# A change to a kernel

A Trainium2 kernel in Tile. Each change is traced through the code before it is run; then its result is given, and at the end why.

## The inputs

From the reference program:

~~~python
kernel_name = 'mk_sandwich_d1_jaxref_r4_4a7449'
_drawn_inputs = setup_inputs
def setup_inputs(seed: int=0):
    np.random.seed(seed)
    _w = jnp.asarray
    def _L0_attn_setup():
        import jax, jax.numpy as jnp
        import numpy as np
        import math
        HIDDEN = 512
        NUM_HEADS = 16
        HEAD_SIZE = HIDDEN // NUM_HEADS
        BATCH = 2
        SEQ = 512
        key = jax.random.key(seed)
        k_x, k_wq, k_bq, k_wo, k_bo = jax.random.split(key, 5)
        scale_in = 1.0 / math.sqrt(HIDDEN)
        return {'x': jax.random.normal(k_x, (BATCH, SEQ, HIDDEN), dtype=jnp.float32), 'Wqkv': jax.random.normal(k_wq, (HIDDEN, 3 * HIDDEN), dtype=jnp.float32) * scale_in, 'bqkv': jax.random.normal(k_bq, (3 * HIDDEN,), dtype=jnp.float32) * 0.01, 'Wo': jax.random.normal(k_wo, (HIDDEN, HIDDEN), dtype=jnp.float32) * scale_in, 'bo': jax.random.normal(k_bo, (HIDDEN,), dtype=jnp.float32) * 0.01}
    _L0_attn_in = _L0_attn_setup()
    def _L0_ffn_setup():
        import jax, jax.numpy as jnp
        import numpy as np
        ZERO_POINT = 128.0
        def _dequant(wq, scale):
            return (wq.astype(jnp.float32) - ZERO_POINT) * scale[:, None]
        key = jax.random.key(seed)
        ks = jax.random.split(key, 7)
        H, I = (512, 2048)
        B, S = (2, 512)
        hidden_state = jax.random.normal(ks[0], (B, S, H), dtype=jnp.float32)
        gate_w = jax.random.randint(ks[1], (I, H), 0, 64, dtype=jnp.int32)
        up_w = jax.random.randint(ks[2], (I, H), 0, 64, dtype=jnp.int32)
        down_w = jax.random.randint(ks[3], (H, I), 0, 64, dtype=jnp.int32)
        gate_scale = jax.random.uniform(ks[4], (I,), dtype=jnp.float32) * 0.02
        up_scale = jax.random.uniform(ks[5], (I,), dtype=jnp.float32) * 0.02
        down_scale = jax.random.uniform(ks[6], (H,), dtype=jnp.float32) * 0.02
        return {'hidden_state': hidden_state, 'gate_w': gate_w, 'gate_scale': gate_scale, 'up_w': up_w, 'up_scale': up_scale, 'down_w': down_w, 'down_scale': down_scale}
    _L0_ffn_in = _L0_ffn_setup()
    _d = {'L0_attn_x': _L0_attn_in['x'], 'L0_attn_Wqkv': _L0_attn_in['Wqkv'], 'L0_attn_bqkv': _L0_attn_in['bqkv'], 'L0_attn_Wo': _L0_attn_in['Wo'], 'L0_attn_bo': _L0_attn_in['bo'], 'L0_ffn_gate_w': _L0_ffn_in['gate_w'], 'L0_ffn_gate_scale': _L0_ffn_in['gate_scale'], 'L0_ffn_up_w': _L0_ffn_in['up_w'], 'L0_ffn_up_scale': _L0_ffn_in['up_scale'], 'L0_ffn_down_w': _L0_ffn_in['down_w'], 'L0_ffn_down_scale': _L0_ffn_in['down_scale']}
    _x0 = _d['L0_attn_x']
    _d['L0_attn_x'] = jax.random.normal(jax.random.fold_in(jax.random.key(seed), 1), (4, 1024, 512), dtype=_x0.dtype)
    del _x0
    return _d
def setup_inputs(seed=0):
    import zlib
    import numpy as np
    out = dict(_drawn_inputs(seed))
    spreads = {}
    factors = {}
    for name, (base, spread) in spreads.items():
        noise = np.random.default_rng([zlib.crc32(name.encode()), seed]).standard_normal(out[name].shape)
        drawn = base * np.exp(spread * noise) if base else spread * noise
        out[name] = jnp.asarray(drawn.astype(out[name].dtype))
    for name, factor in factors.items():
        out[name] = (out[name] * factor).astype(out[name].dtype)
    return out
~~~

## The kernel

This version passes the check below.

~~~python
import math
from contextlib import ExitStack
import concourse.bass as bass
import concourse.tile as tile
from concourse import mybir
from concourse.bass import ts
from concourse.masks import make_identity
from concourse._compat import with_exitstack
F32 = mybir.dt.float32
F32R = mybir.dt.float32r
BF16 = mybir.dt.bfloat16
I32 = mybir.dt.int32
AF = mybir.ActivationFunctionType
ALU = mybir.AluOpType
AX = mybir.AxisListType
P = 128
MASKED = -10000.0
ZERO_POINT = 128.0
EPS = 1e-5
EXACT = 4096.0 - ZERO_POINT
@with_exitstack
def tile_attn_ffn_sandwich(
    ctx: ExitStack,
    tc: tile.TileContext,
    x: bass.AP,
    wqkv: bass.AP,
    bqkv: bass.AP,
    wo: bass.AP,
    bo: bass.AP,
    gate_wt: bass.AP,
    gate_s: bass.AP,
    up_wt: bass.AP,
    up_s: bass.AP,
    down_wt: bass.AP,
    down_s: bass.AP,
    out: bass.AP,
):
    nc = tc.nc
    B, S, H = x.shape
    I = gate_wt.shape[1]
    HC = H // P
    D = 32
    HPB = P // D
    NJ = S // P
    NT = B * NJ
    IC = I // P
    GT = 4
    RSQ = 1.0 / math.sqrt(D)
    IB = 256
    pre = {}
    keep = ctx.enter_context(tc.tile_pool(name="keep", bufs=1))
    dram = ctx.enter_context(
        tc.tile_pool(name="between", bufs=1, space=bass.MemoryType.DRAM)
    )
    x2 = dram.tile([B, S, H], F32, tag="x2", name="x2")
    ident = keep.tile([P, P], F32, tag="ident", name="ident")
    make_identity(nc, ident)
    minus_half = keep.tile([P, 1], F32, tag="minus_half", name="minus_half")
    nc.gpsimd.memset(minus_half, -0.5)
    def mean_rstd(pool, tiles, name):
        n = len(tiles)
        mv = pool.tile([P, n, 2], F32, tag="mv", name=f"mv_{name}")
        for i, t in enumerate(tiles):
            st = pool.tile([P, 6], F32, tag="st", name=f"st_{name}_{i}")
            nc.vector.bn_stats(st, t)
            nc.vector.bn_aggr(mv[:, i, :], st)
        rs = pool.tile([P, n], F32, tag="rs", name=f"rs_{name}")
        nc.gpsimd.tensor_scalar_add(rs, mv[:, :, 1], EPS)
        nc.gpsimd.tensor_tensor(
            mv[:, :, 1], rs, minus_half.to_broadcast((P, n)), ALU.pow
        )
        return mv
    def normalized(dst, src, mv, i):
        nc.vector.tensor_scalar(
            dst, src, mv[:, i, 0:1], mv[:, i, 1:2], ALU.subtract, ALU.mult
        )
    with ExitStack() as actx:
        pctx = actx.enter_context(ExitStack())
        wproj = pctx.enter_context(tc.tile_pool(name="a_proj", bufs=1))
        pxn = pctx.enter_context(tc.tile_pool(name="a_xn", bufs=2))
        def right(name, bufs):
            return actx.enter_context(tc.tile_pool(name=name, bufs=bufs, side="right"))
        e1, e2, e3, p4 = right("a_e1", 1), right("a_e2", 2), right("a_e3", 3), right("a_4", 4)
        cpool = right("a_w", 1)
        p1, p2, p3 = right("a_1", 1), right("a_2", 2), right("a_3", 3)
        ppt = right("a_pt", 5)
        ps_st = actx.enter_context(
            tc.tile_pool(name="a_st", bufs=1, space=bass.MemoryType.PSUM)
        )
        ps_big = actx.enter_context(
            tc.tile_pool(name="a_big", bufs=2, space=bass.MemoryType.PSUM)
        )
        ps_acc = actx.enter_context(
            tc.tile_pool(name="a_acc", bufs=1, space=bass.MemoryType.PSUM)
        )
        wsrc = wqkv.rearrange("(c p) n -> p c n", p=P)
        w_in = {}
        def load_w(hb, parts):
            for which in parts:
                t = wproj.tile([P, HC, P], F32, tag=f"w{which}{hb}", name=f"w{which}{hb}")
                o = which * H + hb * P
                nc.scalar.dma_start(t, wsrc[:, :, o : o + P])
                w_in[which, hb] = t
        wo_sb = cpool.tile([P, HC, H], F32, tag="wo", name="wo_sb")
        b_sb = cpool.tile([P, 3 * HC], F32, tag="b_in", name="b_sb")
        bo_sb = e1.tile([P, H], F32, tag="bo", name="bo_sb")
        nc.scalar.dma_start(b_sb, bqkv)
        load_w(0, range(2))
        rest = [lambda: load_w(0, [2])]
        for hb in range(1, HC):
            rest += [lambda hb=hb, k=k: load_w(hb, [k]) for k in range(3)]
        rest += [
            lambda: nc.scalar.dma_start(wo_sb, wo.rearrange("(c p) n -> p c n", p=P)),
            lambda: nc.scalar.dma_start(bo_sb, bo.to_broadcast((P, H))),
        ]
        bq_sb = cpool.tile([P, HC], F32, tag="bq", name="bq_sb")
        nc.vector.tensor_scalar_mul(bq_sb, b_sb[:, :HC], RSQ)
        ident_bf = cpool.tile([P, P], BF16, tag="ident_bf", name="ident_bf")
        nc.vector.tensor_copy(ident_bf, ident)
        bound = cpool.tile([P, P], F32, tag="bound", name="bound")
        nc.gpsimd.memset(bound, 3.0e38)
        nc.gpsimd.affine_select(
            out=bound, in_=bound, compare_op=ALU.is_ge, fill=MASKED, base=0,
            pattern=[[-1, P]], channel_multiplier=1,
        )
        zero = cpool.tile([P, 1], F32, tag="zero", name="zero")
        nc.gpsimd.memset(zero, 0.0)
        masked = cpool.tile([P, 1], F32, tag="masked", name="masked")
        nc.gpsimd.memset(masked, MASKED)
        ones = cpool.tile([P, D], F32, tag="ones", name="ones")
        nc.gpsimd.memset(ones, 1.0)
        ones_bf = cpool.tile([P, P], BF16, tag="ones_bf", name="ones_bf")
        nc.gpsimd.memset(ones_bf, 1.0)
        sel = cpool.tile([P, P], BF16, tag="sel", name="sel")
        nc.gpsimd.memset(sel, 0.0)
        for h in range(HPB):
            nc.gpsimd.memset(sel[h * D : h * D + 3, h * D : (h + 1) * D], 1.0)
        behind = e1.tile([P, S], F32, tag="behind", name="behind")
        nc.gpsimd.iota(
            behind, pattern=[[-1, S]], base=S - 1, channel_multiplier=0,
            allow_small_or_imprecise_dtypes=True,
        )
        least = [
            cpool.tile([P, 4, HPB], F32, tag=f"least{g}", name=f"least{g}")
            for g in range(S // 512)
        ]
        for g, t in enumerate(least):
            nc.gpsimd.memset(t, -MASKED)
        nc.gpsimd.affine_select(
            out=least[-1], in_=least[-1], compare_op=ALU.is_gt, fill=3.0e38,
            base=4 * P - 1, pattern=[[-P, 4], [0, HPB]], channel_multiplier=-1,
        )
        wide = [
            cpool.tile([P, 4, HPB, D], BF16, tag=f"wide{k}", name=f"wide{k}")
            for k in range(2)
        ]
        for t in wide:
            nc.gpsimd.memset(t, 0.0)
        blocks = [
            src[r * P : (r + 1) * P, k * 512 : (k + 1) * 512]
            for src in (gate_wt, up_wt, down_wt)
            for r in range(src.shape[0] // P)
            for k in range(src.shape[1] // 512)
        ]
        fits = keep.tile([1, 1], I32, tag="fits", name="fits")
        greatest = keep.tile([P, len(blocks)], F32, tag="greatest", name="greatest")
        actx.enter_context(
            tc.manual_schedule(
                engines={
                    mybir.EngineType.PE, mybir.EngineType.Activation,
                    mybir.EngineType.DVE, mybir.EngineType.Pool, mybir.EngineType.SP,
                }
            )
        )
        G = S // 512
        steps = [(b, hb, g) for b in range(B) for hb in range(HC) for g in range(G)]
        at = {}
        n_periods = 0
        for step in steps:
            at[step] = n_periods
            n_periods += 4 * (step[2] + 1)
        LEAD = 12
        state = {}
        later = []
        def by_columns(out, pairs):
            for c, (lhsT, rhs) in enumerate(pairs):
                for k in range(P // D):
                    nc.tensor.matmul(
                        out[k * D : (k + 1) * D, :],
                        lhsT=lhsT[:, k * D : (k + 1) * D],
                        rhs=rhs,
                        start=(c == 0),
                        stop=(c == len(pairs) - 1),
                    )
        def maxima(step, jj, k, halves, alone=False):
            b, hb, g = step
            if ("nm", step) not in state:
                state["nm", step] = e3.tile(
                    [P, 2, 4, HPB], F32, tag="nm", name=f"nm_{b}_{hb}_{g}"
                )
            nm = state["nm", step]
            qT, kT = state["q", b, hb], state["k", b, hb]
            j = 4 * g + jj
            n = min((j + 1) * P - 512 * k, 512)
            for u in halves:
                pool, tag = (ps_st, "st") if alone and u else (ps_big, "big")
                sc = pool.tile(
                    [P, 2, 512], F32, tag=tag,
                    name=f"sc_{b}_{hb}_{j}_{k}_{u}",
                )
                for h in (2 * u, 2 * u + 1):
                    nc.tensor.matmul(
                        sc[:, h % 2, :n],
                        lhsT=qT[h * D : (h + 1) * D, ts(j, P)],
                        rhs=kT[h * D : (h + 1) * D, 512 * k : 512 * k + n],
                        start=True,
                        stop=True,
                    )
                if k == g:
                    nc.vector.tensor_tensor(
                        sc[:, :, n - P : n], sc[:, :, n - P : n],
                        bound.unsqueeze(1).to_broadcast((P, 2, P)), ALU.min,
                    )
                nc.vector.tensor_reduce(
                    nm[:, k, jj, 2 * u : 2 * u + 2], sc[:, :, :n], AX.X, ALU.max, negate=True
                )
        def shift_parts(step):
            g = step[2]
            nm = state["nm", step]
            m = nm[:, 0]
            if g:
                nc.vector.tensor_tensor(m, m, nm[:, 1], ALU.min)
            nc.vector.tensor_tensor(m, m, least[g], ALU.min)
            w = wide[g % 2]
            nc.vector.tensor_copy(w[:, :, :, 0], m)
            nc.vector.tensor_tensor(m, m, w[:, :, :, 0], ALU.subtract)
            nc.vector.tensor_copy(w[:, :, :, 1], m)
            nc.vector.tensor_tensor(w[:, :, :, 2], m, w[:, :, :, 1], ALU.subtract)
        def shift_rows(step):
            b, hb, g = step
            w = wide[g % 2]
            pm = ps_big.tile([P, 4, P], BF16, tag="big", name=f"pm_{b}_{hb}_{g}")
            for jj in range(4):
                nc.tensor.transpose(
                    pm[:, jj, :], w[:, jj].rearrange("p h d -> p (h d)"), ident_bf
                )
            mT = p3.tile([P, 512], BF16, tag="mT", name=f"mT_{b}_{hb}_{g}")
            nc.scalar.copy(mT, pm.rearrange("p j n -> p (j n)"))
            state["mT", step] = mT
        def masked_part(step):
            b, hb, g = step
            mT, vl = state["mT", step], state["vl", b, hb]
            pb = ps_big.tile([P, 512], F32, tag="big", name=f"pb_{b}_{hb}_{g}")
            nc.tensor.matmul(pb, lhsT=sel, rhs=mT, start=True, stop=True)
            t1 = e2.tile([P, 512], F32, tag="t1", name=f"t1_{b}_{hb}_{g}")
            nc.scalar.activation(t1, pb, AF.Exp, bias=masked)
            t2 = e2.tile([P, 512], F32, tag="t2", name=f"t2_{b}_{hb}_{g}")
            def counts():
                if g == G - 1:
                    nc.gpsimd.memset(t1[:, 511:512], 0.0)
                nc.gpsimd.tensor_tensor(t2, behind[:, ts(g, 512)], t1, ALU.mult)
            def sums():
                nc.gpsimd.tensor_tensor(t1, t1, vl[:, 512 * g + 1 : 512 * g + 513], ALU.mult)
            later.extend((counts, sums))
            state["extra", step] = t1, t2
        def weights(step, c, halves):
            b, hb, g = step
            qT, kT, mT = state["q", b, hb], state["k", b, hb], state["mT", step]
            q0 = max(c * P, 512 * g)
            n = 512 * (g + 1) - q0
            st = {}
            for u in halves:
                pool, tag = (ps_big, "big") if u and len(halves) > 1 else (ps_st, "st")
                st[u] = pool.tile([P, 2, 512], F32, tag=tag, name=f"st_{b}_{hb}_{g}_{c}_{u}")
            heads = [h for u in halves for h in (2 * u, 2 * u + 1)]
            for h in heads:
                nc.tensor.matmul(
                    st[h // 2][:, h % 2, :n],
                    lhsT=ones_bf[h * D : h * D + 3, :],
                    rhs=mT[h * D : h * D + 3, 512 - n :],
                    start=True,
                    stop=False,
                )
            for h in heads:
                nc.tensor.matmul(
                    st[h // 2][:, h % 2, :n],
                    lhsT=kT[h * D : (h + 1) * D, ts(c, P)],
                    rhs=qT[h * D : (h + 1) * D, q0 : q0 + n],
                    start=False,
                    stop=True,
                )
            for u in halves:
                pT = ppt.tile([P, 2, 512], F32, tag="pT", name=f"pT_{b}_{hb}_{g}_{c}_{u}")
                nc.scalar.activation(pT[:, :, :n], st[u][:, :, :n], AF.Exp)
                if c >= 4 * g:
                    nc.gpsimd.affine_select(
                        out=pT[:, :, :P], in_=pT[:, :, :P], compare_op=ALU.is_ge, fill=0.0,
                        base=0, pattern=[[0, 2], [1, P]], channel_multiplier=-1,
                    )
                state["pT", step, c, u] = pT
        def values(step, c):
            b, hb, g = step
            v = state["vt", b, hb]
            n = 512 * (g + 1) - max(c * P, 512 * g)
            first, last = c == 0, c == 4 * g + 3
            if first:
                for t in ("po", "pd"):
                    state[t] = ps_acc.tile([P, 512], F32, tag=t, name=f"{t}_{b}_{hb}_{g}")
            pT = [state.pop(("pT", step, c, u)) for u in range(2)]
            for t in ("po", "pd"):
                for h in range(HPB):
                    nc.tensor.matmul(
                        state[t][h * D : (h + 1) * D, 512 - n :],
                        lhsT=v[:, c, h * D : (h + 1) * D] if t == "po" else ones,
                        rhs=pT[h // 2][:, h % 2, :n],
                        start=first,
                        stop=last,
                    )
        def finish(step):
            b, hb, g = step
            if g == 0:
                state["o", b, hb] = p2.tile(
                    [P, S], F32, tag=f"o{hb}", name=f"o_{b}_{hb}"
                )
            o = state["o", b, hb]
            t1, t2 = state.pop(("extra", step))
            nc.vector.tensor_tensor(t2, state["pd"], t2, ALU.add)
            nc.vector.tensor_tensor(t1, state["po"], t1, ALU.add)
            def divide(k):
                nc.vector.reciprocal(t2[:, ts(k, P)], t2[:, ts(k, P)])
                nc.gpsimd.tensor_tensor(
                    o[:, ts(4 * g + k, P)], t1[:, ts(k, P)], t2[:, ts(k, P)], ALU.mult
                )
            for k in range(4):
                later.append(lambda k=k: divide(k))
        def ln_load(b, j):
            xr = e3.tile([P, H], F32, tag="xr", name=f"xr_{b}_{j}")
            nc.sync.dma_start(xr, x[b, j * P : (j + 1) * P, :])
            state["xr", b, j] = xr
        def ln_stats(b, j):
            state["mv", b, j] = mean_rstd(p4, [state["xr", b, j]], f"a{b}_{j}")
        def ln_norm(b, j):
            xn = e2.tile([P, H], F32, tag="xn", name=f"xn_{b}_{j}")
            normalized(xn, state.pop(("xr", b, j)), state.pop(("mv", b, j)), 0)
            state["xn", b, j] = xn
        def ln_turn(b, j):
            if j == 0:
                state["xnT", b] = pxn.tile([P, HC, S], F32, tag="xnT", name=f"xnT_{b}")
            xn = state.pop(("xn", b, j))
            pt = ps_big.tile([P, HC, P], F32, tag="big", name=f"xt_{b}_{j}")
            for c in range(HC):
                nc.tensor.transpose(pt[:, c, :], xn[:, ts(c, P)], ident)
            nc.scalar.copy(state["xnT", b][:, :, ts(j, P)], pt)
        def project(b, hb, which, q):
            xnT = state["xnT", b]
            name = "qkv"[which], b, hb
            if name not in state:
                state[name] = (p3 if which < 2 else p1).tile(
                    [P, S], F32, tag=f"in{which}", name=f"in_{b}_{hb}_{which}"
                )
            pq = ps_big.tile([P, 256], F32, tag="big", name=f"pq_{b}_{hb}_{which}_{q}")
            by_columns(pq, [(w_in[which, hb][:, c, :], xnT[:, c, ts(q, 256)]) for c in range(HC)])
            t = state[name][:, ts(q, 256)]
            if which == 0:
                nc.scalar.activation(t, pq, AF.Identity, bias=bq_sb[:, hb : hb + 1], scale=RSQ)
            else:
                bias = b_sb[:, which * HC + hb : which * HC + hb + 1]
                nc.scalar.activation(t, pq, AF.Identity, bias=bias)
        def turn_v(b, hb, half):
            if half == 0:
                state["vt", b, hb] = p2.tile([P, NJ, P], F32, tag="vt", name=f"vt_{b}_{hb}")
            vT = state["v", b, hb]
            pv = ps_big.tile([P, 4, P], F32, tag="big", name=f"pv_{b}_{hb}_{half}")
            for i in range(4):
                nc.tensor.transpose(pv[:, i, :], vT[:, ts(4 * half + i, P)], ident)
            nc.vector.tensor_copy(state["vt", b, hb][:, 4 * half : 4 * half + 4, :], pv)
        def later_v(b, hb):
            vl = e2.tile([P, S + 1], F32, tag="vl", name=f"vl_{b}_{hb}")
            state["vl", b, hb] = vl
            nc.gpsimd.memset(vl[:, S : S + 1], 0.0)
            nc.vector.tensor_tensor_scan(
                vl[:, S - 1 :: -1], state.pop(("v", b, hb))[:, ::-1],
                zero.to_broadcast((P, S)), 0.0, ALU.add, ALU.add,
            )
        def project_out(b, j, half):
            if half == 0:
                xo = e2.tile([P, H], F32, tag="xo", name=f"xo_{b}_{j}")
                nc.sync.dma_start(xo, x[b, j * P : (j + 1) * P, :])
                state["y"] = e2.tile([P, H], F32, tag="y", name=f"y_{b}_{j}"), xo
            y, xo = state["y"]
            py = ps_big.tile([P, 256], F32, tag="big", name=f"py_{b}_{j}_{half}")
            by_columns(
                py, [(state["o", b, c][:, ts(j, P)], wo_sb[:, c, ts(half, 256)]) for c in range(HC)]
            )
            nc.vector.tensor_tensor(y[:, ts(half, 256)], py, bo_sb[:, ts(half, 256)], ALU.add)
            if half == 1:
                state["ymv", b, j] = mean_rstd(p4, [y], f"o{b}_{j}"), y, xo
        def store_out(b, j):
            mv, y, xo = state.pop(("ymv", b, j))
            normalized(y, y, mv, 0)
            nc.gpsimd.tensor_tensor(xo, xo, y, ALU.add)
            nc.sync.dma_start(x2[b, j * P : (j + 1) * P, :], xo)
        def look_load(n):
            if n < len(blocks):
                state["look", n] = e2.tile([P, 512], I32, tag="look", name=f"look_{n}")
                nc.sync.dma_start(state["look", n], blocks[n])
        def look(n):
            nc.vector.tensor_reduce(
                greatest[:, n : n + 1], state.pop(("look", n)), AX.X, ALU.max,
                apply_absolute_value=True,
            )
            look_load(n + 1)
        def ffn_begin():
            pctx.close()
            pool = ctx.enter_context(tc.tile_pool(name="pre", bufs=1))
            tiles = {
                "gs": [P, IC], "us": [P, IC], "ds": [P, H], "rows": [P, GT, H],
                "hi": [P, HC, GT * P], "lo": [P, HC, GT * P],
                "g": [P, HC, IB], "u": [P, HC, IB], "d": [P, IB // P, H],
            }
            for k, shape in tiles.items():
                dtype = F32 if k in ("gs", "us", "ds", "rows") else F32R
                pre[k] = pool.tile(shape, dtype, tag=f"pre_{k}", name=f"pre_{k}")
            raw = actx.enter_context(tc.tile_pool(name="a_raw", bufs=1))
            for i in range(GT):
                nc.sync.dma_start(pre["rows"][:, i, :], x2[0, i * P : (i + 1) * P, :])
            for k, src in (
                ("g", gate_wt.rearrange("(c p) i -> p c i", p=P)[:, :, :IB]),
                ("u", up_wt.rearrange("(c p) i -> p c i", p=P)[:, :, :IB]),
                ("d", down_wt.rearrange("(k p) h -> p k h", p=P)[:, : IB // P, :]),
            ):
                state["raw", k] = raw.tile(tiles[k], I32, tag=f"raw_{k}", name=f"raw_{k}")
                nc.sync.dma_start(state["raw", k], src)
            nc.sync.dma_start(pre["gs"], gate_s)
            nc.sync.dma_start(pre["us"], up_s)
            nc.sync.dma_start(pre["ds"], down_s.to_broadcast((P, H)))
        def ffn_stage(i):
            if i < GT:
                row = pre["rows"][:, i, :]
                xn = e2.tile([P, H], F32, tag="xn", name=f"xn2_{i}")
                normalized(xn, row, mean_rstd(p4, [row], f"f{i}"), 0)
                state["xn2", i] = xn
            if i > 0:
                xn = state.pop(("xn2", i - 1))
                pt = ps_big.tile([P, HC, P], F32, tag="big", name=f"xt2_{i - 1}")
                for c in range(HC):
                    nc.tensor.transpose(pt[:, c, :], xn[:, ts(c, P)], ident)
                hi, lo = (pre[k][:, :, ts(i - 1, P)] for k in ("hi", "lo"))
                nc.scalar.copy(hi, pt)
                nc.vector.tensor_tensor(lo, pt, hi, ALU.subtract)
            if i < 3:
                k = "gud"[i]
                nc.vector.tensor_scalar_add(pre[k], state.pop(("raw", k)), -ZERO_POINT)
        def check_weights():
            pf = ps_big.tile([P, P], F32, tag="big", name="pf")
            most = p4.tile([P, 1], F32, tag="most", name="most")
            nc.vector.tensor_reduce(most, greatest, AX.X, ALU.max)
            nc.tensor.transpose(pf[:1, :], most, ident)
            top = p4.tile([1, 1], F32, tag="top", name="top")
            nc.vector.tensor_reduce(top, pf[:1, :], AX.X, ALU.max)
            nc.vector.tensor_scalar(fits, top, EXACT, None, ALU.is_le)
        FULL = 1.75
        lanes = {k: [] for k in ("qk", "v", "out")}
        whole = {k: [] for k in ("rows", "ln", "turn")}
        emitted = {}
        def put(lane, cost, due, ready, f, *args):
            lane.append((cost, due, ready, f, args))
        def count(what):
            emitted[what] = emitted.get(what, 0) + 1
        def in_piece(b, hb, which, q):
            project(b, hb, which, q)
            count(("v" if which == 2 else "qk", b, hb))
        def ln_stage(b, j):
            if j < NJ:
                ln_load(b, j)
            if 0 <= j - 1 < NJ:
                ln_stats(b, j - 1)
            if 0 <= j - 2 < NJ:
                ln_norm(b, j - 2)
            if 0 <= j - 3 < NJ:
                ln_turn(b, j - 3)
            count(("ln", b))
        def turn_piece(b, hb, half):
            turn_v(b, hb, half)
            if half:
                later_v(b, hb)
        def out_piece(b, j, half):
            if half == 0 and ("ymv", b, j - 1) in state:
                store_out(b, j - 1)
            project_out(b, j, half)
        NQ = S // 256
        for b in range(B):
            here, after = at[b, 0, 0], at[b, 0, 0] + n_periods // B
            for j in range(NJ + 3):
                put(whole["ln"], 0, here - 24, lambda p, t=here - 46: p >= t, ln_stage, b, j)
            for hb in range(HC):
                i = at[b, hb, 0]
                for q in range(NQ):
                    for which in range(2):
                        put(lanes["qk"], FULL, i - LEAD - 1,
                            lambda p, b=b, i=i: p >= i - 24 and emitted.get(("ln", b)) == NJ + 3,
                            in_piece, b, hb, which, q)
                early = 2 if (b, hb) == (B - 1, HC - 1) else 0
                for q in range(NQ):
                    put(lanes["v"], FULL, i - 4 - 2 * early,
                        lambda p, b=b, i=i - early:
                            p >= i - 11 and emitted.get(("ln", b)) == NJ + 3,
                        in_piece, b, hb, 2, q)
                for half in range(2):
                    put(whole["turn"], 0, i - 2,
                        lambda p, b=b, hb=hb, n=NQ // 2 * (half + 1):
                            emitted.get(("v", b, hb), 0) >= n,
                        turn_piece, b, hb, half)
            for j in range(NJ):
                for half in range(2):
                    due = after + (36 if b == B - 2 else 15)
                    put(lanes["out"], FULL, min(due, n_periods - 1 if j < 4 else n_periods + 9),
                        lambda p, t=after - 5 if j < 4 else after + 3: p >= t,
                        out_piece, b, j, half)
            put(lanes["out"], 0.1, due, lambda p: True, store_out, b, NJ - 1)
        def heads(of, p):
            return sorted(
                (lane[0][1], k) for k, lane in of.items() if lane and lane[0][2](p)
            )
        def piece(lane):
            cost, due, ready, f, args = lane.pop(0)
            f(*args)
            return cost
        spare = [0.0]
        def rate(p):
            may = sorted(w[:2][::-1] for lane in lanes.values() for w in lane if w[2](p))
            got = total = 0.0
            for due, cost in may:
                total += cost
                got = max(got, total / max(due + 1 - p, 1))
            return got
        def fill(p, most):
            while most > 0:
                ahead = heads(lanes, p)
                if not ahead:
                    spare[0] = min(spare[0], FULL)
                    return
                due, k = ahead[0]
                if spare[0] < lanes[k][0][0] / 2 and due > p:
                    return
                spare[0] -= piece(lanes[k])
                most -= 1
        def fill_whole(p):
            ahead = heads(whole, p)
            if ahead:
                piece(whole[ahead[0][1]])
            return bool(ahead)
        while emitted.get(("ln", 0)) != NJ + 3:
            piece(whole["ln"])
            if emitted["ln", 0] >= NJ:
                rest.pop(0)()
            turned = emitted["ln", 0] - 3
            if turned > 0 and turned % 2 == 0:
                for _ in range(2):
                    piece(lanes["qk"])
        assert emitted["qk", 0, 0] == 2 * NQ
        units = []
        for step in steps:
            g = step[2]
            units += [(step, jj, 0) for jj in range(4) if g]
            units += [(step, jj, g) for jj in (3, 2, 1, 0)]
        tiles = [(step, c) for step in steps for c in range(4 * (step[2] + 1))]
        looks = iter(range(len(blocks)))
        look_load(0)
        for p in range(-LEAD, n_periods + 1):
            unit = units[p + LEAD] if p + LEAD < len(units) else None
            now = tiles[p] if 0 <= p < n_periods else None
            before = tiles[p - 1] if p >= 1 else None
            spare[0] = max(spare[0], -FULL / 2) + rate(p)
            if rest:
                rest.pop(0)()
            for u in range(2):
                if now and (unit or u == 0):
                    weights(*now, [u] if unit else range(2))
                if unit and now:
                    maxima(*unit, [1 - u])
                elif unit and u == 0:
                    maxima(*unit, range(2), alone=True)
                if later:
                    later.pop(0)()
                if u == 0:
                    if before:
                        values(*before)
                        if before[1] == 4 * before[0][2] + 3:
                            finish(before[0])
                    if not fill_whole(p) and (not now or now[1] - 4 * now[0][2] > 1):
                        fill(p, 1)
            if unit and unit[1:] == (0, unit[0][2]):
                shift_parts(unit[0])
                put(whole["rows"], 0, p, lambda q, p=p: q > p, shift_rows, unit[0])
            if now and now[1] == 1:
                put(whole["rows"], 0, p + 1, lambda q, p=p: q > p, masked_part, now[0])
            fill(p, 9)
            if p >= 0 and p % 4 != 3:
                n = next(looks, None)
                if n is not None:
                    look(n)
            if p > at[B - 1, HC - 1, 0] - LEAD and not pre and not (lanes["qk"] or lanes["v"]):
                ffn_begin()
                for i in range(GT + 1):
                    put(whole["ln"], 0, n_periods, lambda q, t=p + 3 + i: q >= t, ffn_stage, i)
                put(whole["ln"], 0, n_periods, lambda q: True, check_weights)
        for k in ("rows", "ln", "turn"):
            assert not whole[k], (k, len(whole[k]))
        while later:
            later.pop(0)()
        assert next(looks, None) is None and pre
        while lanes["out"]:
            piece(lanes["out"])
        assert not any(lanes.values()), lanes
    def ffn(exact):
        MM = F32R if exact else F32
        with ExitStack() as fctx:
            fctx.enter_context(
                tc.manual_schedule(
                    engines={
                        mybir.EngineType.PE, mybir.EngineType.Activation,
                        mybir.EngineType.DVE, mybir.EngineType.Pool,
                    }
                )
            )
            def pool(name, bufs, **kw):
                return fctx.enter_context(
                    tc.tile_pool(name=name, bufs=bufs, reuse_waits="tile", **kw)
                )
            wpool = pool("f_w", 1)
            p1 = pool("f_1", 1)
            p3 = pool("f_3", 3)
            p2 = pool("f_2", 2)
            p4 = pool("f_4", 4)
            spool = pool("f_stage", 3)
            e1 = pool("f_e", 1)
            ps_acc = pool("f_acc", 1, space=bass.MemoryType.PSUM)
            ps_gu = pool("f_gu", 4, space=bass.MemoryType.PSUM)
            gs_sb, us_sb, ds_sb = pre["gs"], pre["us"], pre["ds"]
            gw, uw, dw = [], [], []
            gsrc = gate_wt.rearrange("(c p) i -> p c i", p=P)
            usrc = up_wt.rearrange("(c p) i -> p c i", p=P)
            dsrc = down_wt.rearrange("(k p) h -> p k h", p=P)
            def load_blocks(k):
                for blocks, what, src, shape in (
                    (gw, "g", gsrc[:, :, ts(k, IB)], [P, HC, IB]),
                    (uw, "u", usrc[:, :, ts(k, IB)], [P, HC, IB]),
                    (dw, "d", dsrc[:, ts(k, IB // P), :], [P, IB // P, H]),
                ):
                    raw = spool.tile(shape, I32, tag="raw", name=f"raw_{what}{k}")
                    nc.sync.dma_start(raw, src)
                    w = wpool.tile(shape, MM, tag=f"{what}{k}", name=f"{what}{k}")
                    nc.vector.tensor_scalar_add(w, raw, -ZERO_POINT)
                    blocks.append(w)
            rows, means, xns, normed = {}, {}, {}, {}
            def load_rows(t0):
                b, j = divmod(t0, NJ)
                t = p2.tile([P, GT, H], F32, tag="x2", name=f"x2_{t0}")
                rows[t0] = [t[:, i, :] for i in range(GT)]
                for i, row in enumerate(rows[t0]):
                    nc.sync.dma_start(row, x2[b, (j + i) * P : (j + i + 1) * P, :])
            def layernorm_means(t0, tiles):
                mv = mean_rstd(p4, [rows[t0][i] for i in tiles], f"f{t0 + tiles[0]}")
                for k, i in enumerate(tiles):
                    means[t0 + i] = mv, k
            def layernorm_tile(t0, i):
                if i == 0:
                    if exact and t0 // GT % 2 == 0:
                        normed[t0] = [pre["hi"], pre["lo"]]
                    else:
                        normed[t0] = [
                            (p1 if exact else p2).tile(
                                [P, HC, GT * P], MM, tag=f"xnT2{k}", name=f"xnT2{k}_{t0}"
                            )
                            for k in range(1 + exact)
                        ]
                xn = p2.tile([P, H], F32, tag="xn2", name=f"xn2_{t0 + i}")
                normalized(xn, rows[t0][i], *means[t0 + i])
                xns[t0 + i] = xn
            def layernorm_turn(t0, i):
                xn = xns.pop(t0 + i)
                pt = ps_gu.tile([P, HC, P], F32, tag="gu", name=f"xt2_{t0 + i}")
                for c in range(HC):
                    nc.tensor.transpose(pt[:, c, :], xn[:, ts(c, P)], ident)
                parts = [t[:, :, ts(i, P)] for t in normed[t0]]
                nc.scalar.copy(parts[0], pt)
                if exact:
                    nc.vector.tensor_tensor(parts[1], pt, parts[0], ALU.subtract)
            def gate_up(t0, i):
                pg = ps_gu.tile([P, 512], F32, tag="gu", name=f"pg_{t0}_{i}")
                pu = ps_gu.tile([P, 512], F32, tag="gu", name=f"pu_{t0}_{i}")
                xnT = normed[t0]
                for dst, w in ((pg, gw), (pu, uw)):
                    for c in range(HC):
                        for k, part in enumerate(xnT):
                            nc.tensor.matmul(
                                dst,
                                lhsT=w[i * P // IB][:, c, ts(i % (IB // P), P)],
                                rhs=part[:, c, :],
                                start=(c == 0 and k == 0),
                                stop=(c == HC - 1 and k == len(xnT) - 1),
                            )
                s = p2.tile([P, 512], F32, tag="s", name=f"s_{t0}_{i}")
                nc.scalar.activation(s, pg, AF.Silu, scale=gs_sb[:, i : i + 1])
                h = (p2 if exact else p3).tile([P, 512], F32, tag="h", name=f"h_{t0}_{i}")
                nc.vector.scalar_tensor_tensor(
                    h, pu, us_sb[:, i : i + 1], s, ALU.mult, ALU.mult
                )
                if not exact:
                    return [h]
                parts = [
                    p3.tile([P, 512], F32R, tag=f"h{k}", name=f"h{k}_{t0}_{i}")
                    for k in range(2)
                ]
                nc.scalar.copy(parts[0], h)
                nc.vector.tensor_tensor(parts[1], h, parts[0], ALU.subtract)
                return parts
            acc = {}
            def down(t0, i, h, tiles=range(GT)):
                if i == 0:
                    acc[t0] = [
                        ps_acc.tile([P, H], F32, tag=f"acc{t}", name=f"acc_{t0}_{t}")
                        for t in range(GT)
                    ]
                for t in tiles:
                    for k, part in enumerate(h):
                        nc.tensor.matmul(
                            acc[t0][t],
                            lhsT=part[:, ts(t, P)],
                            rhs=dw[i * P // IB][:, i % (IB // P), :],
                            start=(i == 0 and k == 0),
                            stop=(i == IC - 1 and k == len(h) - 1),
                        )
            def empty(t0, i):
                if i == 0:
                    out_y[t0] = e1.tile([P, GT, H], F32, tag="y2", name=f"y2_{t0}"), {}
                nc.vector.tensor_tensor(out_y[t0][0][:, i, :], acc[t0][i], ds_sb, ALU.mult)
            def measure(t0, i):
                y, mv = out_y[t0]
                mv[i] = mean_rstd(p4, [y[:, i, :]], f"y{t0 + i}")
            def store(t0, i, last=False):
                y, mv = out_y[t0]
                b, j = divmod(t0 + i, NJ)
                normalized(y[:, i, :], y[:, i, :], mv[i], 0)
                add = nc.vector if last else nc.gpsimd
                add.tensor_tensor(y[:, i, :], y[:, i, :], rows[t0][i], ALU.add)
                nc.sync.dma_start(out[b, j * P : (j + 1) * P, :], y[:, i, :])
            out_y = {}
            if exact:
                for blocks, k in (gw, "g"), (uw, "u"), (dw, "d"):
                    blocks.append(pre[k])
                rows[0] = [pre["rows"][:, i, :] for i in range(GT)]
                normed[0] = [pre["hi"], pre["lo"]]
            else:
                load_rows(0)
                layernorm_means(0, range(GT))
                for i in range(GT):
                    layernorm_tile(0, i)
                    layernorm_turn(0, i)
                load_blocks(0)
            kept = []
            for t0 in range(0, NT, GT):
                for i in range(IC):
                    kept.append((t0, i, gate_up(t0, i)))
                    if t0 == 0 and i % 2 == 0 and i < IC - 2:
                        load_blocks(i // 2 + 1)
                    was, nxt = t0 - GT, t0 + GT
                    if was >= 0 and 1 <= i <= 2:
                        for t in (2 * i - 2, 2 * i - 1):
                            measure(was, t)
                    if was >= 0 and 2 <= i <= 5:
                        store(was, i - 2)
                    if nxt < NT and i == 5:
                        load_rows(nxt)
                    if nxt < NT and i == 7:
                        layernorm_means(nxt, range(GT))
                    if nxt < NT and 0 <= i - 9 < GT:
                        layernorm_turn(nxt, i - 9)
                    if nxt < NT and 0 <= i - 8 < GT:
                        layernorm_tile(nxt, i - 8)
                    if len(kept) > 1 and (nxt < NT or i < IC - 2):
                        done = kept.pop(0)
                        down(*done)
                        if done[1] == IC - 1:
                            for t in range(GT):
                                empty(done[0], t)
            t0 = NT - GT
            for t in range(GT + 1):
                if t < GT:
                    for step in kept[:-1]:
                        down(*step, [t])
                if t > 0:
                    down(*kept[-1], [t - 1])
                    if t > 1:
                        empty(t0, t - 2)
                        measure(t0, t - 2)
                    if t > 2:
                        store(t0, t - 3)
            empty(t0, GT - 1)
            measure(t0, GT - 1)
            store(t0, GT - 2)
            store(t0, GT - 1, last=True)
    all_fit = nc.values_load(fits, min_val=0, max_val=1)
    with tc.If(all_fit == 1) as branch:
        ffn(True)
    with branch.Else():
        ffn(False)
def kernel(**inputs):
    import numpy as np
    import concourse.bacc as bacc
    from concourse.bass_utils import run_bass_kernel_spmd
    a = {k: np.asarray(v) for k, v in inputs.items()}
    x = a["L0_attn_x"]
    columns = lambda v: np.ascontiguousarray(v.reshape(-1, P).T)
    row = lambda v: np.ascontiguousarray(v.reshape(1, -1))
    given = {
        "x": x,
        "wqkv": a["L0_attn_Wqkv"],
        "bqkv": columns(a["L0_attn_bqkv"]),
        "wo": a["L0_attn_Wo"],
        "bo": row(a["L0_attn_bo"]),
        "gate_wt": np.ascontiguousarray(a["L0_ffn_gate_w"].T),
        "gate_s": columns(a["L0_ffn_gate_scale"]),
        "up_wt": np.ascontiguousarray(a["L0_ffn_up_w"].T),
        "up_s": columns(a["L0_ffn_up_scale"]),
        "down_wt": np.ascontiguousarray(a["L0_ffn_down_w"].T),
        "down_s": row(a["L0_ffn_down_scale"]),
    }
    nc = bacc.Bacc("TRN2", target_bir_lowering=False, num_devices=1)
    arrays, args = {}, []
    for name, v in given.items():
        v = np.ascontiguousarray(v)
        arrays[f"in_{name}"] = v
        args.append(
            nc.dram_tensor(f"in_{name}", v.shape, mybir.dt.from_np(v.dtype), kind="ExternalInput").ap()
        )
    args.append(nc.dram_tensor("out_0", x.shape, F32, kind="ExternalOutput").ap())
    with tile.TileContext(nc) as tc:
        tile_attn_ffn_sandwich(tc, *args)
    r = run_bass_kernel_spmd(nc, [arrays], core_ids=[0])
    return r.results[0]["out_0"]
~~~

## The check

Each version is built for the chip and then run in the instruction-level simulator with its race detector on. The run must end, and the outputs must be finite and agree with the reference within bounds. A version can fail by a data race, a semaphore race, a deadlock, NaN or inf, wrong values, a read of memory that it has not written, or a refusal by the build. The simulator fills memory that was never written with NaN and refuses most reads of bytes that still belong to an earlier tile. Tile gives a tile its slot at its first write; tiles of one tag take their slots in the order in which the code first writes them, while other ready work may be reordered; a deadlock over slots is found when the kernel is built. The race detector takes semaphore waits and drains, with what follows from them, as order. Queue order serves between TensorE's matmuls and transposes, except in the row-tile case below; on another engine it does not order a compute instruction's write after an earlier compute instruction's read, whatever the distance. It also counts as data races, when nothing orders them, two engines on one PSUM bank and 32-partition quadrant, reads included; two matmuls from different row tiles of one tiling mode into one bank and quadrant; and two Pool instructions in which different Q7 cores both read or both write the same 16 partitions, the cores being counted from each operand's start partition. A wait on an engine's compute instruction covers its earlier compute instructions. Most reads of SBUF or PSUM bytes last written under another tensor's name are refused, padding included.

## Change 1, to the kernel above

~~~diff
--- before.py
+++ after.py
@@ -74,6 +74,12 @@
         nc.vector.tensor_scalar(
             dst, src, mv[:, i, 0:1], mv[:, i, 1:2], ALU.subtract, ALU.mult
         )
+    def weight_blocks(k):
+        return (
+            gate_wt.rearrange("(c p) i -> p c i", p=P)[:, :, ts(k, IB)],
+            up_wt.rearrange("(c p) i -> p c i", p=P)[:, :, ts(k, IB)],
+            down_wt.rearrange("(k p) h -> p k h", p=P)[:, ts(k, IB // P), :],
+        )
     with ExitStack() as actx:
         pctx = actx.enter_context(ExitStack())
         wproj = pctx.enter_context(tc.tile_pool(name="a_proj", bufs=1))
@@ -386,7 +392,7 @@
             if half == 0:
                 xo = e2.tile([P, H], F32, tag="xo", name=f"xo_{b}_{j}")
                 nc.sync.dma_start(xo, x[b, j * P : (j + 1) * P, :])
-                state["y"] = e2.tile([P, H], F32, tag="y", name=f"y_{b}_{j}"), xo
+                state["y"] = e3.tile([P, H], F32, tag="y", name=f"y_{b}_{j}"), xo
             y, xo = state["y"]
             py = ps_big.tile([P, 256], F32, tag="big", name=f"py_{b}_{j}_{half}")
             by_columns(
@@ -394,6 +400,8 @@
             )
             nc.vector.tensor_tensor(y[:, ts(half, 256)], py, bo_sb[:, ts(half, 256)], ALU.add)
             if half == 1:
+                if ("ymv", b, j - 1) in state:
+                    store_out(b, j - 1)
                 state["ymv", b, j] = mean_rstd(p4, [y], f"o{b}_{j}"), y, xo
         def store_out(b, j):
             mv, y, xo = state.pop(("ymv", b, j))
@@ -410,6 +418,16 @@
                 apply_absolute_value=True,
             )
             look_load(n + 1)
+        def load_raw(k):
+            raw = [
+                pre["stage"].tile(shape, I32, tag="raw", name=f"raw_{what}{k}")
+                for what, shape in (
+                    ("g", [P, HC, IB]), ("u", [P, HC, IB]), ("d", [P, IB // P, H])
+                )
+            ]
+            for t, src in zip(raw, weight_blocks(k)):
+                nc.sync.dma_start(t, src)
+            return raw
         def ffn_begin():
             pctx.close()
             pool = ctx.enter_context(tc.tile_pool(name="pre", bufs=1))
@@ -421,25 +439,16 @@
             for k, shape in tiles.items():
                 dtype = F32 if k in ("gs", "us", "ds", "rows") else F32R
                 pre[k] = pool.tile(shape, dtype, tag=f"pre_{k}", name=f"pre_{k}")
-            raw = actx.enter_context(tc.tile_pool(name="a_raw", bufs=1))
+            pre["stage"] = ctx.enter_context(
+                tc.tile_pool(name="f_stage", bufs=3, reuse_waits="tile")
+            )
             for i in range(GT):
                 nc.sync.dma_start(pre["rows"][:, i, :], x2[0, i * P : (i + 1) * P, :])
-            for k, src in (
-                ("g", gate_wt.rearrange("(c p) i -> p c i", p=P)[:, :, :IB]),
-                ("u", up_wt.rearrange("(c p) i -> p c i", p=P)[:, :, :IB]),
-                ("d", down_wt.rearrange("(k p) h -> p k h", p=P)[:, : IB // P, :]),
-            ):
-                state["raw", k] = raw.tile(tiles[k], I32, tag=f"raw_{k}", name=f"raw_{k}")
-                nc.sync.dma_start(state["raw", k], src)
+            pre["raw"] = load_raw(0)
             nc.sync.dma_start(pre["gs"], gate_s)
             nc.sync.dma_start(pre["us"], up_s)
             nc.sync.dma_start(pre["ds"], down_s.to_broadcast((P, H)))
         def ffn_stage(i):
-            if i < GT:
-                row = pre["rows"][:, i, :]
-                xn = e2.tile([P, H], F32, tag="xn", name=f"xn2_{i}")
-                normalized(xn, row, mean_rstd(p4, [row], f"f{i}"), 0)
-                state["xn2", i] = xn
             if i > 0:
                 xn = state.pop(("xn2", i - 1))
                 pt = ps_big.tile([P, HC, P], F32, tag="big", name=f"xt2_{i - 1}")
@@ -448,9 +457,16 @@
                 hi, lo = (pre[k][:, :, ts(i - 1, P)] for k in ("hi", "lo"))
                 nc.scalar.copy(hi, pt)
                 nc.vector.tensor_tensor(lo, pt, hi, ALU.subtract)
+            if i < GT:
+                row = pre["rows"][:, i, :]
+                xn = e2.tile([P, H], F32, tag="xn", name=f"xn2_{i}")
+                normalized(xn, row, mean_rstd(p4, [row], f"f{i}"), 0)
+                state["xn2", i] = xn
             if i < 3:
                 k = "gud"[i]
-                nc.vector.tensor_scalar_add(pre[k], state.pop(("raw", k)), -ZERO_POINT)
+                nc.vector.tensor_scalar_add(pre[k], pre["raw"][i], -ZERO_POINT)
+            if i == 3:
+                pre["raw"] = load_raw(1)
         def check_weights():
             pf = ps_big.tile([P, P], F32, tag="big", name="pf")
             most = p4.tile([P, 1], F32, tag="most", name="most")
@@ -484,10 +500,6 @@
             turn_v(b, hb, half)
             if half:
                 later_v(b, hb)
-        def out_piece(b, j, half):
-            if half == 0 and ("ymv", b, j - 1) in state:
-                store_out(b, j - 1)
-            project_out(b, j, half)
         NQ = S // 256
         for b in range(B):
             here, after = at[b, 0, 0], at[b, 0, 0] + n_periods // B
@@ -516,7 +528,7 @@
                     due = after + (36 if b == B - 2 else 15)
                     put(lanes["out"], FULL, min(due, n_periods - 1 if j < 4 else n_periods + 9),
                         lambda p, t=after - 5 if j < 4 else after + 3: p >= t,
-                        out_piece, b, j, half)
+                        project_out, b, j, half)
             put(lanes["out"], 0.1, due, lambda p: True, store_out, b, NJ - 1)
         def heads(of, p):
             return sorted(
@@ -633,23 +645,20 @@
             p3 = pool("f_3", 3)
             p2 = pool("f_2", 2)
             p4 = pool("f_4", 4)
-            spool = pool("f_stage", 3)
             e1 = pool("f_e", 1)
             ps_acc = pool("f_acc", 1, space=bass.MemoryType.PSUM)
             ps_gu = pool("f_gu", 4, space=bass.MemoryType.PSUM)
             gs_sb, us_sb, ds_sb = pre["gs"], pre["us"], pre["ds"]
             gw, uw, dw = [], [], []
-            gsrc = gate_wt.rearrange("(c p) i -> p c i", p=P)
-            usrc = up_wt.rearrange("(c p) i -> p c i", p=P)
-            dsrc = down_wt.rearrange("(k p) h -> p k h", p=P)
             def load_blocks(k):
-                for blocks, what, src, shape in (
-                    (gw, "g", gsrc[:, :, ts(k, IB)], [P, HC, IB]),
-                    (uw, "u", usrc[:, :, ts(k, IB)], [P, HC, IB]),
-                    (dw, "d", dsrc[:, ts(k, IB // P), :], [P, IB // P, H]),
+                shapes = [P, HC, IB], [P, HC, IB], [P, IB // P, H]
+                given = pre["raw"] if k == 1 else [None] * 3
+                for blocks, what, src, shape, raw in zip(
+                    (gw, uw, dw), "gud", weight_blocks(k), shapes, given
                 ):
-                    raw = spool.tile(shape, I32, tag="raw", name=f"raw_{what}{k}")
-                    nc.sync.dma_start(raw, src)
+                    if raw is None:
+                        raw = pre["stage"].tile(shape, I32, tag="raw", name=f"raw_{what}{k}")
+                        nc.sync.dma_start(raw, src)
                     w = wpool.tile(shape, MM, tag=f"{what}{k}", name=f"{what}{k}")
                     nc.vector.tensor_scalar_add(w, raw, -ZERO_POINT)
                     blocks.append(w)
@@ -799,7 +808,7 @@
                         store(t0, t - 3)
             empty(t0, GT - 1)
             measure(t0, GT - 1)
-            store(t0, GT - 2)
+            store(t0, GT - 2, last=True)
             store(t0, GT - 1, last=True)
     all_fit = nc.values_load(fits, min_val=0, max_val=1)
     with tc.If(all_fit == 1) as branch:
~~~

### Trace

1. The diff, hunk by hunk.
   - `weight_blocks(k)`: new helper giving three DRAM views of gate, up and down at `ts(k, IB)`.
   - `project_out`: tag `y` moves from `e2` (2 slots) to `e3` (3 slots). `store_out(b, j - 1)` moves from the start of half 0 to half 1, before `mean_rstd`.
   - `load_raw(k)`: three I32 tiles of one tag, `raw`, in `pre["stage"]`, filled by `nc.sync.dma_start`.
   - `ffn_begin`: pool `a_raw` (three tags, one slot each, closed with `actx`) becomes `f_stage` (one tag, `bufs=3`, held by `ctx`). `pre["raw"] = load_raw(0)`.
   - `ffn_stage`: transpose part moved above the normalize part. Dequantization reads `pre["raw"][i]`, and at `i == 3` comes `pre["raw"] = load_raw(1)`.
   - `out_piece` removed, `project_out` put in the lane directly.
   - `ffn`: its own `spool` is gone. `load_blocks(k)` takes `pre["raw"]` for `k == 1` and otherwise a new `pre["stage"]` tile.
   - Tail: `store(t0, GT - 2, last=True)` adds on VectorE.

2. Views. Does `weight_blocks(0)` equal the old slices? `ts(0, 256)` is 0:256 for gate and up. For down, `ts(0, 2)` on `p k h` is chunks 0 and 1. For k=1 the slices are 256:512 and chunks 2:4, which the old `load_blocks` also took. Each shape is [128, 4, 256] or [128, 2, 512], 4096 bytes per partition. This closes.

3. Output pieces. Trip j=0: half 0 writes `xo_0` and opens `y_0`; half 1 finds no `("ymv", b, -1)` and sets `("ymv", b, 0)`. Trip j=1: half 0 opens `xo_1` and `y_1`; half 1 runs `store_out(b, 0)`, then the statistics of `y_1`. Trip j=2, half 0: `xo_2` needs the slot of `xo_0`, whose last reader is the store DMA already written in the code. At j=7 `store_out(b, 6)` runs in half 1, and `put(..., store_out, b, NJ - 1)` handles 7. At most two `xo` and two `y` tiles are live against 2 and 3 slots, so no wait points forward.

4. Space. `y` goes from 4096 to 6144 bytes. Attention phase per partition, with 32-byte padding:
   - right side: `e1` 6144, `e2` 2*(5*2048+4128)=28736, `e3` 3*(128+2048+2048)=12672, `p4` 640, `cpool` 11936, `p1` 4096, `p2` 40960, `p3` 27648, `ppt` 20480, together 153312;
   - left side: `keep` 768, `a_proj` 24576, `a_xn` 32768, together 58112.

   The sum is 211424, against 208 KiB = 212992 by the Trainium skill's SBUF page, which gives that limit as approximate. Room is 1568 bytes if the figure is exact. After `pctx.close()`, `pre` (about 39 KB) plus 12288 for the stage stays under the 57344 freed. It fits on the printed figures, narrowly.

5. `ffn_stage` order. i=0 makes `xn2_0` and dequantizes gate. i=1 transposes `xn2_0`, makes `xn2_1`, dequantizes up. i=2 does down. i=3 transposes `xn2_2`, makes `xn2_3`, then `load_raw(1)`. i=4 transposes `xn2_3` only. Every pop follows its write.

6. Slots at `load_raw(1)`. The three slots hold `raw_g0`, `raw_u0`, `raw_d0`; their only readers are the `tensor_scalar_add` calls of i=0, 1, 2, all earlier in the code on DVE. The SP DMAs wait for those and then take the slots. No cycle here. After this `raw_g1`, `raw_u1`, `raw_d1` fill all three slots of tag `raw`, and nothing in the attention part reads them.

7. Who reads the block-1 tiles, and when? Only `load_blocks(1)`, through `given = pre["raw"] if k == 1 else [None] * 3`. `ffn` is traced twice, `ffn(True)` in the `If` and `ffn(False)` in the `Else`, and `pre["raw"]` is not replaced in between. Each block-1 tile therefore has readers in both branches, while each branch also allocates more tiles of the same tag.

8. The `Else` branch by hand. `ffn(False)` runs `load_rows(0)`, the layernorm, then `load_blocks(0)`. There `raw is None`, so `pre["stage"].tile(...)` is asked for a new `raw_g0`, first written by `nc.sync.dma_start(raw, src)`. All slots of the tag are taken by earlier tiles. `raw_g1` still has a read to come in this branch: `nc.vector.tensor_scalar_add(w, raw, -ZERO_POINT)` in `load_blocks(1)`, called in the main loop at t0=0, i=0.
   - The new `raw_g0` DMA needs a slot, hence the release of a block-1 tile, hence the DVE read in `load_blocks(1)`.
   - DVE is in this branch's `manual_schedule` set, so its order is code order. The read in `load_blocks(1)` comes after the `tensor_scalar_add` of `load_blocks(0)`, which reads the new `raw_g0`, which waits on that DMA.

   This is a closed cycle on one engine's order and one slot. SP is not in the set, but moving the DMA earlier or later does not free a slot.

9. The `If` branch by hand. `exact` takes block 0 from `pre`, so the first call is `load_blocks(1)`, which reads the three held tiles. Next, at i=2, `load_blocks(2)` asks for `raw_g2` in the slot of `raw_g1`. A tile is released after all its accessors, and `raw_g1` is read again in `Else`, later in the code. The slot is wanted inside `If` before that accessor exists in the order. How the builder treats exclusive branches is not printed; taken plainly, this is a second slot wait on something that comes later. Step 8 does not depend on it.

10. Does it help that the weights (0 to 63, under `EXACT`) always select `ffn(True)` at run time? No: both branches are built, and a slot deadlock is found during the build. In the earlier version each `ffn` call had its own `f_stage`, empty at `load_blocks(0)`, so no held tile stood in the way.

11. Remaining edit. `store(t0, GT - 2, last=True)` uses `nc.vector.tensor_tensor` on `y` and `rows`, both fp32 in SBUF and both starting at partition 0. Legal, and the following DMA reads `y` through a tracked dependency. Closed.

12. Weighing. The output reordering, the views and the tail hold; space is narrow but holds on the printed figures. The fault met first is the staging tag: three slots hold block 1 across the branch, and `ffn(False)` must stage three block-0 tiles before it reads block 1. It is certain on every schedule, because DVE order is fixed there. The forecast is a deadlock over the slots of `raw`, reported by the build.

Verdict before the run: it deadlocks (chance of passing: 5 in 100).

### Result

The version deadlocked.

~~~text
DeadlockException: Deadlock detected!
Tile raw_g2_13804 (needed by I-13805, InstDMACopy from kernel.py::661) is waiting for a slot of tag 'raw' of pool 'f_stage' (bufs=3); all of that tag's slots are held by raw_d1_12662, raw_g1_12660, raw_u1_12661.
Tile x2_12_15280 (needed by I-15281, InstDMACopy from kernel.py::671) is waiting for a slot of tag 'x2' of pool 'f_2' (bufs=2); all of that tag's slots are held by x2_4_13930, x2_8_14630.
If the tiles on a line above must be live at the same time, raise bufs= for their tag or give some of them another tag.
  line 848, in kernel: with tile.TileContext(nc) as tc:
~~~

## Trying a fix

Step 9 found it. raw_g2_13804, staged by load_blocks(2) in ffn(True), finds all 3 slots held by raw_g1, raw_u1 and raw_d1, which ffn(False) still reads. The x2_12 line is likely downstream. Fresh blocks, including step 8's raw_g0, need staging apart from the held tiles.

~~~diff
--- before.py
+++ after.py
@@ -646,4 +646,5 @@
             p2 = pool("f_2", 2)
             p4 = pool("f_4", 4)
+            spool = pool("f_raw", 1)
             e1 = pool("f_e", 1)
             ps_acc = pool("f_acc", 1, space=bass.MemoryType.PSUM)
@@ -658,5 +659,5 @@
                 ):
                     if raw is None:
-                        raw = pre["stage"].tile(shape, I32, tag="raw", name=f"raw_{what}{k}")
+                        raw = spool.tile(shape, I32, tag="raw", name=f"raw_{what}{k}")
                         nc.sync.dma_start(raw, src)
                     w = wpool.tile(shape, MM, tag=f"{what}{k}", name=f"{what}{k}")
~~~

Block 1 keeps its three slots across both branches, while other blocks pass through one slot of a pool local to each ffn; each DMA waits only for an earlier DVE read. The new 4096 bytes bring ffn(False) to about 210176 bytes per partition, below the attention phase's 211424; three slots would overflow. Remaining risks are that attention total and a hidden fault in the output reordering or the prefetch. Chance of passing: 85 in 100.

The patched version passed the check.

The run confirms that block 1 can stay held across both branches once other blocks stage elsewhere, though not on a chip. The patch cures the fault and keeps the prefetch. It gives up overlap: blocks staged inside `ffn` share one slot, formerly three. "each DMA waits only for an earlier DVE read" is false; for each branch's first, no earlier tile of `spool` used its slot. `ffn(False)` was built but not executed, since the weights select `ffn(True)`.

## Why change 1 failed

The rule comes from the message and the trace of slots: a tile's slot is freed only after all its accessors, and because `ffn` is traced twice, the accessors in both bodies count. A body that needs such a slot can never get it. Before the change each `ffn` call owned its `f_stage`, so no staging tile spanned both branches.

On a chip. The build stops while the instructions are being ordered, so no program exists and nothing reaches a chip.

The trace in hindsight. The outcome was right but the ranking was not. Step 9 decided it. Step 12 is false: "The fault met first is the staging tag: three slots hold block 1 across the branch, and `ffn(False)` must stage three block-0 tiles". The first stop is in `ffn(True)`, before any `Else` tile is wanted. Step 9 left the handling of exclusive branches open; the result settles it. Step 8's cycle follows from the code but no run tested it alone; the patched version lacks it too, because the new `raw_g0` goes into `spool`, which holds no tile of block 1. Step 4's sums recount to 211424 and 1568.

To carry over. When a staging tile is prefetched before an `If`/`Else` and read in both bodies, check whether either body asks its tag for another slot. The slot stays held across both bodies, so such a tile needs a tag that no body refills, or enough `bufs` that the bodies can refill the other slots.
